# A change to a kernel

A Trainium2 kernel in Tile. Each change is traced through the code before it is run; then its result is given, and at the end why.

## The kernel

This version passes the check below.

~~~python
import itertools
from contextlib import ExitStack
import concourse.bass as bass
import concourse.tile as tile
from concourse import mybir
from concourse._compat import with_exitstack
from concourse.masks import make_identity
F32 = mybir.dt.float32
BF16 = mybir.dt.bfloat16
I32 = mybir.dt.int32
AF = mybir.ActivationFunctionType
ALU = mybir.AluOpType
AX = mybir.AxisListType
PSUM = bass.MemoryType.PSUM
P = 128
P_ASEM = 0.6
LN_EPS = 1e-5
RMS_EPS = 1e-6
Q_EPS = 1e-5
MAGIC = 12582912.0
RSQRT_SEED = float(0x5F3759DF)
@with_exitstack
def flamingo_gated_kernel(
    ctx: ExitStack,
    tc: tile.TileContext,
    x: bass.AP,
    ctx_t: bass.AP,
    g_x: bass.AP,
    g_f: bass.AP,
    w_att: bass.AP,
    b_att: bass.AP,
    w1t: bass.AP,
    w2t: bass.AP,
    w3t: bass.AP,
    out: bass.AP,
):
    nc = tc.nc
    B, S, D = x.shape
    H = w1t.shape[1]
    TB = S // P
    ND = D // P
    NH = H // P
    G = 2
    NG = B * TB // G
    CHUNKS = [(c, min(512, H - c)) for c in range(0, H, 512)]
    W3S = 3
    TBLK = 6
    const = ctx.enter_context(tc.tile_pool(name="const", bufs=1))
    wpool = ctx.enter_context(tc.tile_pool(name="wpool", bufs=1))
    wst = ctx.enter_context(tc.tile_pool(name="wst", bufs=8))
    xpool = ctx.enter_context(tc.tile_pool(name="xpool", bufs=B))
    s1 = ctx.enter_context(tc.tile_pool(name="s1", bufs=2))
    ff = ctx.enter_context(tc.tile_pool(name="ff", bufs=2))
    small = ctx.enter_context(tc.tile_pool(name="small", bufs=3))
    ps_gu = ctx.enter_context(tc.tile_pool(name="ps_gu", bufs=2, space=PSUM))
    ps_t = ctx.enter_context(tc.tile_pool(name="ps_t", bufs=2, space=PSUM))
    ps_o = ctx.enter_context(tc.tile_pool(name="ps_o", bufs=2, space=PSUM))
    wcols = const.tile([P, 2], F32, name="wcols")
    nc.sync.dma_start(wcols, w_att.rearrange("o (k p) -> p (o k)", p=P))
    gates = const.tile([P, 3], F32, name="gates")
    for i, src in enumerate((g_x, g_f, b_att)):
        nc.sync.dma_start(gates[:, i : i + 1], src.partition_broadcast(P))
    ctx_sb = const.tile([P, B * S], F32, name="ctx_sb")
    nc.sync.dma_start(ctx_sb, ctx_t)
    xs = []
    for b in range(B):
        xb = xpool.tile([P, TB, D], F32, tag="x", name=f"x_{b}")
        xs.append(xb)
    for b in range(2):
        nc.sync.dma_start(xs[b], x[b].rearrange("(t p) d -> p t d", p=P))
    def load_w12(src, tag):
        tiles = []
        for k in range(ND):
            t = wst.tile([P, H], F32, tag="wst", name=f"{tag}_{k}")
            (nc.scalar if k % 2 else nc.sync).dma_start(t, src[k * P : (k + 1) * P, :])
            tiles.append(t)
        return tiles
    w1f = load_w12(w1t, "w1f")
    w2f = load_w12(w2t, "w2f")
    for b in range(2, B):
        nc.sync.dma_start(xs[b], x[b].rearrange("(t p) d -> p t d", p=P))
    ident = const.tile([P, P], BF16, name="ident")
    make_identity(nc, ident)
    ones = const.tile([P, P], F32, name="ones")
    nc.vector.memset(ones, 1.0)
    wj = const.tile([P, P], F32, name="wj")
    nc.vector.tensor_scalar(wj, ones, wcols[:, 1:2], None, ALU.mult)
    gt = const.tile([P, 2], F32, name="gt")
    nc.scalar.activation(gt, gates[:, 0:2], AF.Tanh)
    c_sig = const.tile([P, 1], F32, name="c_sig")
    nc.vector.tensor_scalar(c_sig, gt[:, 0:1], 0.5 * P_ASEM, None, ALU.mult)
    c_adj = const.tile([P, 1], F32, name="c_adj")
    nc.vector.tensor_scalar(c_adj, gt[:, 0:1], 1.0 - P_ASEM, None, ALU.mult)
    def rsqrt(w, n, tag):
        sh = small.tile([P, n], I32, tag=f"{tag}_sh", name=f"{tag}_sh")
        nc.vector.tensor_scalar(sh, w.bitcast(I32), 1, None, ALU.logical_shift_right)
        y = small.tile([P, n], F32, tag=f"{tag}_y", name=f"{tag}_y")
        nc.vector.tensor_scalar(y.bitcast(I32), sh, -1.0, RSQRT_SEED, ALU.mult, ALU.add)
        p = small.tile([P, n], F32, tag=f"{tag}_p", name=f"{tag}_p")
        for _ in range(3):
            nc.vector.scalar_tensor_tensor(p, y, -0.5, y, ALU.mult, ALU.mult)
            nc.vector.tensor_tensor(p, p, w, ALU.mult)
            nc.vector.scalar_tensor_tensor(y, p, 1.5, y, ALU.add, ALU.mult)
        return y
    def ternary(parts, dsts, n_elem, tag):
        n = len(parts)
        acc = small.tile([P, n], F32, tag="w_acc", name=f"{tag}_acc")
        for i, w in enumerate(parts):
            junk = s1.tile([P, W3S * D], BF16, tag="junk", name=f"{tag}_junk_{i}", bufs=1)
            nc.scalar.activation(
                junk[:, : w.shape[1]], w, AF.Abs, accum_out=acc[:, i : i + 1]
            )
        tot = ps_o.tile([P, 512], F32, tag="po", name=f"{tag}_tot")
        nc.tensor.matmul(tot[:, :n], ones, acc, start=True, stop=True)
        mean = const.tile([P, 1], F32, name=f"{tag}_mean")
        nc.vector.tensor_reduce(mean, tot[:, :n], AX.X, ALU.add)
        nc.vector.tensor_scalar(mean, mean, 1.0 / n_elem, Q_EPS, ALU.mult, ALU.max)
        inv = const.tile([P, 1], F32, name=f"{tag}_inv")
        nc.vector.reciprocal(inv, mean)
        for i, (w, dst) in enumerate(zip(parts, dsts)):
            nc.vector.tensor_scalar(w, w, inv, 1.0, ALU.mult, ALU.min)
            nc.vector.tensor_scalar(w, w, -1.0, MAGIC, ALU.max, ALU.add)
            if i % 2:
                nc.gpsimd.tensor_scalar(dst, w, -MAGIC, 1.0, ALU.add, ALU.mult)
            else:
                nc.scalar.activation(dst, w, AF.Copy, bias=-MAGIC)
        return mean
    w1q = wpool.tile([P, ND, H], BF16, name="w1q")
    w2q = wpool.tile([P, ND, H], BF16, name="w2q")
    w3q = wpool.tile([P, NH, D], BF16, name="w3q")
    a1 = const.tile([P, B * TB], F32, name="a1")
    a2 = const.tile([P, B * TB], F32, name="a2")
    d1 = const.tile([P, B * TB], F32, name="d1")
    hts = {}
    def stage1(b):
        xb = xs[b]
        pj = ps_o.tile([P, 512], F32, tag="po", name=f"pj_{b}")
        nc.tensor.matmul(pj[:, :S], wj, ctx_sb[:, b * S : (b + 1) * S], start=True, stop=True)
        pi = ps_o.tile([P, 512], F32, tag="po", name=f"pi_{b}")
        for t in range(TB):
            o = b * S + t * P
            nc.tensor.matmul(
                pi[:, t : t + 1], ctx_sb[:, o : o + P], wcols[:, 0:1], start=True, stop=True
            )
        si = small.tile([P, TB], F32, tag="si", name=f"si_{b}")
        nc.vector.tensor_scalar(si, pi[:, :TB], gates[:, 2:3], 0.5, ALU.add, ALU.mult)
        def stats(tag):
            mv = small.tile([P, TB, 2], F32, tag=f"{tag}_mv", name=f"{tag}_mv_{b}")
            for t in range(TB):
                st = small.tile([P, 6], F32, tag=f"{tag}_st", name=f"{tag}_st_{b}_{t}")
                nc.vector.bn_stats(st, xb[:, t, :])
                nc.vector.bn_aggr(mv[:, t, :], st)
            return mv
        mv = stats("l1")
        w = small.tile([P, TB], F32, tag="l1_w", name=f"l1_w_{b}")
        nc.vector.tensor_scalar(w, mv[:, :, 1], LN_EPS, None, ALU.add)
        rstd = rsqrt(w, TB, "l1")
        sc = small.tile([P, TB], F32, tag="sc", name=f"sc_{b}")
        nc.vector.tensor_scalar(sc, rstd, c_adj, None, ALU.mult)
        sh = small.tile([P, TB], F32, tag="sh", name=f"sh_{b}")
        nc.vector.scalar_tensor_tensor(sh, mv[:, :, 0], -1.0, sc, ALU.mult, ALU.mult)
        nc.vector.tensor_scalar(sh, sh, c_sig, None, ALU.add)
        nc.vector.tensor_scalar(sc, sc, 1.0, None, ALU.add)
        for t in range(TB):
            th = s1.tile([P, S], F32, tag="th", name=f"th_{b}_{t}")
            nc.scalar.activation(th, pj[:, :S], AF.Tanh, bias=si[:, t : t + 1], scale=0.5)
            nc.gpsimd.tensor_scalar(
                xb[:, t, :], xb[:, t, :], sc[:, t : t + 1], sh[:, t : t + 1], ALU.mult, ALU.add
            )
            nc.vector.scalar_tensor_tensor(
                xb[:, t, :], th, c_sig, xb[:, t, :], ALU.mult, ALU.add
            )
            yield
        mv2 = stats("l2")
        nm = small.tile([P, TB], F32, tag="nm", name=f"nm_{b}")
        nc.vector.tensor_scalar(nm, mv2[:, :, 0], -1.0, None, ALU.mult)
        w2 = small.tile([P, TB], F32, tag="l2_w", name=f"l2_w_{b}")
        nc.vector.tensor_scalar(w2, mv2[:, :, 1], LN_EPS, RMS_EPS, ALU.add, ALU.mult)
        nc.vector.tensor_tensor(w2, w2, mv2[:, :, 1], ALU.add)
        r = rsqrt(w2, TB, "l2")
        xc = s1.tile([P, TB, D], F32, tag="xc", name=f"xc_{b}", bufs=1)
        am = small.tile([P, TB], F32, tag="am", name=f"am_{b}")
        for t in range(TB):
            nc.scalar.activation(
                xc[:, t, :], xb[:, t, :], AF.Identity, bias=nm[:, t : t + 1], scale=1.0
            )
        nc.vector.tensor_reduce(am, xc, AX.X, ALU.max, apply_absolute_value=True)
        qs = quant_scales(am, r, TB, "q1", d1[:, b * TB : (b + 1) * TB])
        yield
        ht = s1.tile([P, ND, S], BF16, tag="ht", name=f"ht_{b}")
        for t in range(TB):
            nc.gpsimd.tensor_scalar(
                xc[:, t, :], xc[:, t, :], qs[:, t : t + 1], MAGIC, ALU.mult, ALU.add
            )
            q = s1.tile([P, D], BF16, tag="q1", name=f"q1_{b}_{t}")
            nc.vector.tensor_scalar(q, xc[:, t, :], MAGIC, None, ALU.subtract)
            pt = ps_t.tile([P, TBLK, P], BF16, tag="pt", name=f"pt1_{b}_{t}")
            for k in range(ND):
                nc.tensor.transpose(pt[:, k, :], q[:, k * P : (k + 1) * P], ident)
            nc.scalar.copy(ht[:, :, t * P : (t + 1) * P], pt[:, :ND, :])
            yield
        hts[b] = ht
    def quant_scales(am, r, n, tag, deq):
        c = small.tile([P, n], F32, tag=f"{tag}_c", name=f"{tag}_c")
        nc.vector.tensor_tensor(c, am, r, ALU.mult)
        nc.vector.tensor_scalar(c, c, Q_EPS, None, ALU.max)
        nc.vector.tensor_scalar(deq, c, 1.0 / 127.0, None, ALU.mult)
        qs = small.tile([P, n], F32, tag=f"{tag}_qs", name=f"{tag}_qs")
        nc.vector.reciprocal(qs, c)
        nc.vector.scalar_tensor_tensor(qs, qs, 127.0, r, ALU.mult, ALU.mult)
        return qs
    def dequant1(b, m1, m2):
        cols = slice(b * TB, (b + 1) * TB)
        nc.vector.tensor_scalar(a1[:, cols], d1[:, cols], m1, None, ALU.mult)
        nc.vector.tensor_scalar(a2[:, cols], d1[:, cols], m2, None, ALU.mult)
    quantised = {}
    def ffn_in(g):
        am = small.tile([P, G], F32, tag="f_am", name=f"f_am_{g}")
        ss = small.tile([P, G], F32, tag="f_ss", name=f"f_ss_{g}")
        tt = ff.tile([P, G, H], F32, tag="t", name=f"t_{g}")
        for j in range(G):
            n = g * G + j
            b, t = divmod(n, TB)
            ht = hts[b]
            for c, (c0, cn) in enumerate(CHUNKS):
                pg = ps_gu.tile([P, 512], F32, tag="pg", name=f"pg_{n}_{c}")
                pu = ps_gu.tile([P, 512], F32, tag="pu", name=f"pu_{n}_{c}")
                for k in range(ND):
                    lhs = ht[:, k, t * P : (t + 1) * P]
                    for po, wq in ((pg, w1q), (pu, w2q)):
                        nc.tensor.matmul(
                            po[:, :cn], lhs, wq[:, k, c0 : c0 + cn],
                            start=(k == 0), stop=(k == ND - 1),
                        )
                sl = ff.tile([P, 512], F32, tag="sl", name=f"sl_{n}_{c}", bufs=3)
                nc.scalar.activation(sl[:, :cn], pg[:, :cn], AF.Silu, scale=a1[:, n : n + 1])
                nc.vector.scalar_tensor_tensor(
                    tt[:, j, c0 : c0 + cn], pu[:, :cn], a2[:, n : n + 1], sl[:, :cn],
                    ALU.mult, ALU.mult,
                )
            sq = ff.tile([P, H], BF16, tag="sq", name=f"sq_{n}", bufs=1)
            nc.scalar.activation(sq, tt[:, j, :], AF.Square, accum_out=ss[:, j : j + 1])
            nc.vector.tensor_reduce(
                am[:, j : j + 1], tt[:, j, :], AX.X, ALU.max, apply_absolute_value=True
            )
            yield
        w = small.tile([P, G], F32, tag="f_w", name=f"f_w_{g}")
        nc.vector.tensor_scalar(w, ss, 1.0 / H, RMS_EPS, ALU.mult, ALU.add)
        r = rsqrt(w, G, "f")
        dq = small.tile([P, G], F32, tag="f_dq", name=f"f_dq_{g}")
        qs = quant_scales(am, r, G, "q2", dq)
        q = ff.tile([P, G, H], BF16, tag="q2", name=f"q2_{g}")
        for j in range(G):
            nc.gpsimd.tensor_scalar(
                tt[:, j, :], tt[:, j, :], qs[:, j : j + 1], MAGIC, ALU.mult, ALU.add
            )
            nc.gpsimd.tensor_scalar(q[:, j, :], tt[:, j, :], -MAGIC, 1.0, ALU.add, ALU.mult)
        quantised[g] = q, dq
        yield
    def ffn_out(g, c_out):
        q, dq = quantised.pop(g)
        nc.vector.tensor_scalar(dq, dq, c_out, None, ALU.mult)
        for j in range(G):
            n = g * G + j
            b, t = divmod(n, TB)
            qt = ff.tile([P, NH, P], BF16, tag="qt", name=f"qt_{n}")
            for f0 in range(0, NH, TBLK):
                fn = min(TBLK, NH - f0)
                pt = ps_t.tile([P, TBLK, P], BF16, tag="pt", name=f"pt2_{n}_{f0}")
                for f in range(fn):
                    nc.tensor.transpose(
                        pt[:, f, :], q[:, j, (f0 + f) * P : (f0 + f + 1) * P], ident
                    )
                if f0 == 0:
                    nc.scalar.copy(qt[:, f0 : f0 + fn, :], pt[:, :fn, :])
                else:
                    nc.vector.tensor_copy(qt[:, f0 : f0 + fn, :], pt[:, :fn, :])
            po = ps_o.tile([P, 512], F32, tag="po", name=f"po_{n}")
            for f in range(NH):
                nc.tensor.matmul(
                    po[:, :D], qt[:, f, :], w3q[:, f, :], start=(f == 0), stop=(f == NH - 1)
                )
            xt = xs[b][:, t, :]
            nc.vector.scalar_tensor_tensor(
                xt, po[:, :D], dq[:, j : j + 1], xt, ALU.mult, ALU.add
            )
            nc.sync.dma_start(out[b, t * P : (t + 1) * P, :], xt)
            yield
    def run(*steps):
        left = list(steps)
        while left:
            left = [s for s in left if next(s, left) is not left]
    run(stage1(0))
    run(stage1(1))
    m1 = ternary(w1f, [w1q[:, k, :] for k in range(ND)], D * H, "w1")
    m2 = ternary(w2f, [w2q[:, k, :] for k in range(ND)], D * H, "w2")
    dequant1(0, m1, m2)
    dequant1(1, m1, m2)
    w3f, w3d = [], []
    for i, f0 in enumerate(range(0, NH, W3S)):
        fn = min(W3S, NH - f0)
        t = wst.tile([P, W3S * D], F32, tag="wst", name=f"w3f_{f0}")
        tv = t[:, : fn * D]
        nc.sync.dma_start(
            tv.rearrange("p (f d) -> p f d", d=D),
            w3t[f0 * P : (f0 + fn) * P, :].rearrange("(f p) d -> p f d", p=P),
        )
        w3f.append(tv)
        w3d.append(w3q[:, f0 : f0 + fn, :].rearrange("p f d -> p (f d)"))
    per = TB // G
    c_out = const.tile([P, 1], F32, name="c_out")
    for g in range(NG):
        b = g // per + 2
        if b < B and g % per == 0:
            later = stage1(b)
        run(ffn_in(g), itertools.islice(later, TB + 1 if b < B else 0))
        if g == 0:
            m3 = ternary(w3f, w3d, D * H, "w3")
            nc.vector.tensor_tensor(c_out, m3, gt[:, 1:2], ALU.mult)
        else:
            run(ffn_out(g - 1, c_out))
        if b < B and g % per == per - 1:
            run(later)
            dequant1(b, m1, m2)
    run(ffn_out(NG - 1, c_out))
_OUT = ((4, 512, 512), "float32")
def kernel(**inputs):
    import numpy as _np
    import concourse.bacc as _bacc
    import concourse.tile as _tile
    from concourse import mybir as _mybir
    from concourse.bass_utils import run_bass_kernel_spmd as _run
    c = inputs["ctx_512"]
    given = {
        "x": inputs["x"],
        "ctx_t": _np.asarray(c).reshape(-1, c.shape[-1]).T,
        "g_xattn": inputs["g_xattn"],
        "g_ffn": inputs["g_ffn"],
        "w_att": inputs["L0_xattn_W"],
        "b_att": inputs["L0_xattn_b"],
        "w1t": _np.asarray(inputs["L0_ffn_w1"]).T,
        "w2t": _np.asarray(inputs["L0_ffn_w2"]).T,
        "w3t": _np.asarray(inputs["L0_ffn_w3"]).T,
    }
    nc = _bacc.Bacc("TRN2", target_bir_lowering=False, num_devices=1)
    arrays, args = {}, []
    for name, a in given.items():
        a = _np.ascontiguousarray(a)
        arrays[f"in_{name}_dram"] = a
        args.append(
            nc.dram_tensor(
                f"in_{name}_dram", a.shape, _mybir.dt.from_np(a.dtype), kind="ExternalInput"
            ).ap()
        )
    shape, dtype = _OUT
    args.append(
        nc.dram_tensor(
            "out_0_dram", shape, _mybir.dt.from_np(_np.dtype(dtype)), kind="ExternalOutput"
        ).ap()
    )
    with _tile.TileContext(nc) as tc:
        flamingo_gated_kernel(tc, *args)
    r = _run(nc, [arrays], core_ids=[0])
    return r.results[0]["out_0_dram"]
~~~

## The check

Each version is built for the chip and then run in the instruction-level simulator with its race detector on. The run must end, and the outputs must be finite and agree with the reference within bounds. A version can fail by a data race, a semaphore race, a deadlock, NaN or inf, wrong values, a read of memory that it has not written, or a refusal by the build. The simulator fills memory that was never written with NaN and refuses most reads of bytes that still belong to an earlier tile. Tile gives a tile its slot at its first write; tiles of one tag take their slots in the order in which the code first writes them, while other ready work may be reordered; a deadlock over slots is found when the kernel is built. The race detector takes semaphore waits and drains, with what follows from them, as order. Queue order serves between TensorE's matmuls and transposes, except in the row-tile case below; on another engine it does not order a compute instruction's write after an earlier compute instruction's read, whatever the distance. It also counts as data races, when nothing orders them, two engines on one PSUM bank and 32-partition quadrant, reads included; two matmuls from different row tiles of one tiling mode into one bank and quadrant; and two Pool instructions in which different Q7 cores both read or both write the same 16 partitions, the cores being counted from each operand's start partition. A wait on an engine's compute instruction covers its earlier compute instructions. Most reads of SBUF or PSUM bytes last written under another tensor's name are refused, padding included.

## Change 1, to the kernel above

~~~diff
--- before.py
+++ after.py
@@ -1,4 +1,3 @@
-import itertools
 from contextlib import ExitStack
 import concourse.bass as bass
 import concourse.tile as tile
@@ -6,8 +5,9 @@
 from concourse._compat import with_exitstack
 from concourse.masks import make_identity
 F32 = mybir.dt.float32
+F16 = mybir.dt.float16
 BF16 = mybir.dt.bfloat16
-I32 = mybir.dt.int32
+I16 = mybir.dt.int16
 AF = mybir.ActivationFunctionType
 ALU = mybir.AluOpType
 AX = mybir.AxisListType
@@ -17,8 +17,10 @@
 LN_EPS = 1e-5
 RMS_EPS = 1e-6
 Q_EPS = 1e-5
-MAGIC = 12582912.0
-RSQRT_SEED = float(0x5F3759DF)
+CLIP1 = Q_EPS * (LN_EPS * RMS_EPS) ** 0.5
+CLIP2 = Q_EPS * RMS_EPS**0.5
+M16 = 1536.0
+MAGIC16 = 12582912.0 + float(0x6600)
 @with_exitstack
 def flamingo_gated_kernel(
     ctx: ExitStack,
@@ -36,293 +38,584 @@
 ):
     nc = tc.nc
     B, S, D = x.shape
+    C = ctx_t.shape[0]
     H = w1t.shape[1]
     TB = S // P
+    NT = B * TB
     ND = D // P
     NH = H // P
-    G = 2
-    NG = B * TB // G
     CHUNKS = [(c, min(512, H - c)) for c in range(0, H, 512)]
     W3S = 3
-    TBLK = 6
+    act, dve, pool, pe, sp = nc.scalar, nc.vector, nc.gpsimd, nc.tensor, nc.sync
     const = ctx.enter_context(tc.tile_pool(name="const", bufs=1))
     wpool = ctx.enter_context(tc.tile_pool(name="wpool", bufs=1))
-    wst = ctx.enter_context(tc.tile_pool(name="wst", bufs=8))
     xpool = ctx.enter_context(tc.tile_pool(name="xpool", bufs=B))
+    big = ctx.enter_context(tc.tile_pool(name="big", bufs=12))
     s1 = ctx.enter_context(tc.tile_pool(name="s1", bufs=2))
     ff = ctx.enter_context(tc.tile_pool(name="ff", bufs=2))
-    small = ctx.enter_context(tc.tile_pool(name="small", bufs=3))
+    small = ctx.enter_context(tc.tile_pool(name="small", bufs=4))
     ps_gu = ctx.enter_context(tc.tile_pool(name="ps_gu", bufs=2, space=PSUM))
-    ps_t = ctx.enter_context(tc.tile_pool(name="ps_t", bufs=2, space=PSUM))
     ps_o = ctx.enter_context(tc.tile_pool(name="ps_o", bufs=2, space=PSUM))
-    wcols = const.tile([P, 2], F32, name="wcols")
-    nc.sync.dma_start(wcols, w_att.rearrange("o (k p) -> p (o k)", p=P))
-    gates = const.tile([P, 3], F32, name="gates")
-    for i, src in enumerate((g_x, g_f, b_att)):
-        nc.sync.dma_start(gates[:, i : i + 1], src.partition_broadcast(P))
-    ctx_sb = const.tile([P, B * S], F32, name="ctx_sb")
-    nc.sync.dma_start(ctx_sb, ctx_t)
-    xs = []
+    ctx.enter_context(tc.manual_schedule())
+    row = const.tile([1, 2 * C + 3], F32, name="row")
+    act.dma_start(row[:, : 2 * C], w_att)
+    for i, src in enumerate((b_att, g_x, g_f)):
+        act.dma_start(row[:, 2 * C + i : 2 * C + i + 1], src.rearrange("(o n) -> o n", o=1))
+    xs, ctxs = [], {}
     for b in range(B):
-        xb = xpool.tile([P, TB, D], F32, tag="x", name=f"x_{b}")
-        xs.append(xb)
-    for b in range(2):
-        nc.sync.dma_start(xs[b], x[b].rearrange("(t p) d -> p t d", p=P))
+        xs.append(xpool.tile([P, TB, D], F32, tag="x", name=f"x_{b}"))
+    def load_x(b, t0, n):
+        sp.dma_start(
+            xs[b][:, t0 : t0 + n, :],
+            x[b, t0 * P : (t0 + n) * P, :].rearrange("(t p) d -> p t d", p=P),
+        )
+    def load_ctx(b):
+        ctxs[b] = s1.tile([P, S], F32, tag="ctx", name=f"ctx_{b}", bufs=B)
+        sp.dma_start(ctxs[b], ctx_t[:, b * S : (b + 1) * S])
     def load_w12(src, tag):
         tiles = []
         for k in range(ND):
-            t = wst.tile([P, H], F32, tag="wst", name=f"{tag}_{k}")
-            (nc.scalar if k % 2 else nc.sync).dma_start(t, src[k * P : (k + 1) * P, :])
-            tiles.append(t)
+            t = big.tile([P, W3S * D], F32, tag="big", name=f"{tag}_{k}")
+            sp.dma_start(t[:, :H], src[k * P : (k + 1) * P, :])
+            tiles.append(t[:, :H])
         return tiles
+    load_x(0, 0, 2)
+    load_ctx(0)
+    load_x(0, 2, 2)
     w1f = load_w12(w1t, "w1f")
     w2f = load_w12(w2t, "w2f")
+    load_ctx(1)
+    load_x(1, 0, 2)
+    load_x(1, 2, 2)
+    load_ctx(2)
+    load_ctx(3)
+    w3f = []
+    for f0 in range(0, NH, W3S):
+        fn = min(W3S, NH - f0)
+        t = big.tile([P, W3S * D], F32, tag="big", name=f"w3f_{f0}")
+        sp.dma_start(
+            t[:, : fn * D].rearrange("p (f d) -> p f d", d=D),
+            w3t[f0 * P : (f0 + fn) * P, :].rearrange("(f p) d -> p f d", p=P),
+        )
+        w3f.append(t[:, : fn * D])
     for b in range(2, B):
-        nc.sync.dma_start(xs[b], x[b].rearrange("(t p) d -> p t d", p=P))
-    ident = const.tile([P, P], BF16, name="ident")
+        load_x(b, 0, 2)
+        load_x(b, 2, 2)
+    ones = const.tile([P, P], F32, name="ones")
+    dve.memset(ones, 1.0)
+    mhalf = const.tile([P, TB], F32, name="mhalf")
+    dve.memset(mhalf, -0.5)
+    ident = const.tile([P, P], F16, name="ident")
     make_identity(nc, ident)
-    ones = const.tile([P, P], F32, name="ones")
-    nc.vector.memset(ones, 1.0)
-    wj = const.tile([P, P], F32, name="wj")
-    nc.vector.tensor_scalar(wj, ones, wcols[:, 1:2], None, ALU.mult)
+    warm = const.tile([P, 1], F32, name="warm")
+    act.activation(warm, ones[:, 0:1], AF.Tanh)
+    bc = ps_o.tile([P, 512], F32, tag="po", name="bc")
+    wj_ps, wi_ps, par_ps = bc[:, :P], bc[:, P : P + 1], bc[:, P + 1 : P + 4]
+    pe.matmul(wi_ps, row[:, :C], ones[0:1, 0:1], start=True, stop=True)
+    pe.matmul(wj_ps, row[:, C : 2 * C], ones[0:1, :], start=True, stop=True)
+    pe.matmul(par_ps, ones[0:1, :], row[:, 2 * C :], start=True, stop=True)
+    wc = const.tile([P, P + 4], F32, name="wc")
+    dve.tensor_copy(wc, bc[:, : P + 4])
+    wj, wi = wc[:, :P], wc[:, P : P + 1]
+    b_c, gates = wc[:, P + 1 : P + 2], wc[:, P + 2 : P + 4]
     gt = const.tile([P, 2], F32, name="gt")
-    nc.scalar.activation(gt, gates[:, 0:2], AF.Tanh)
+    act.activation(gt, gates, AF.Tanh)
     c_sig = const.tile([P, 1], F32, name="c_sig")
-    nc.vector.tensor_scalar(c_sig, gt[:, 0:1], 0.5 * P_ASEM, None, ALU.mult)
+    dve.tensor_scalar(c_sig, gt[:, 0:1], 0.5 * P_ASEM, None, ALU.mult)
     c_adj = const.tile([P, 1], F32, name="c_adj")
-    nc.vector.tensor_scalar(c_adj, gt[:, 0:1], 1.0 - P_ASEM, None, ALU.mult)
-    def rsqrt(w, n, tag):
-        sh = small.tile([P, n], I32, tag=f"{tag}_sh", name=f"{tag}_sh")
-        nc.vector.tensor_scalar(sh, w.bitcast(I32), 1, None, ALU.logical_shift_right)
+    dve.tensor_scalar(c_adj, gt[:, 0:1], 1.0 - P_ASEM, None, ALU.mult)
+    n_adj = const.tile([P, 1], F32, name="n_adj")
+    dve.tensor_scalar(n_adj, gt[:, 0:1], P_ASEM - 1.0, None, ALU.mult)
+    def newton(eng, r, y, w, n, tag):
+        p = small.tile([P, n], F32, tag=f"{tag}_p", name=f"{tag}_p")
+        eng.tensor_tensor(p, y, y, ALU.mult)
+        eng.tensor_tensor(p, p, w, ALU.mult)
+        eng.tensor_scalar(p, p, -0.5, 1.5, ALU.mult, ALU.add)
+        eng.tensor_tensor(r, y, p, ALU.mult)
+    def rsqrt(eng, w, n, tag):
         y = small.tile([P, n], F32, tag=f"{tag}_y", name=f"{tag}_y")
-        nc.vector.tensor_scalar(y.bitcast(I32), sh, -1.0, RSQRT_SEED, ALU.mult, ALU.add)
-        p = small.tile([P, n], F32, tag=f"{tag}_p", name=f"{tag}_p")
-        for _ in range(3):
-            nc.vector.scalar_tensor_tensor(p, y, -0.5, y, ALU.mult, ALU.mult)
-            nc.vector.tensor_tensor(p, p, w, ALU.mult)
-            nc.vector.scalar_tensor_tensor(y, p, 1.5, y, ALU.add, ALU.mult)
-        return y
-    def ternary(parts, dsts, n_elem, tag):
-        n = len(parts)
-        acc = small.tile([P, n], F32, tag="w_acc", name=f"{tag}_acc")
-        for i, w in enumerate(parts):
-            junk = s1.tile([P, W3S * D], BF16, tag="junk", name=f"{tag}_junk_{i}", bufs=1)
-            nc.scalar.activation(
-                junk[:, : w.shape[1]], w, AF.Abs, accum_out=acc[:, i : i + 1]
-            )
+        pool.tensor_tensor(y, w, mhalf[:, :n], ALU.pow)
+        r = small.tile([P, n], F32, tag=f"{tag}_r", name=f"{tag}_r")
+        newton(eng, r, y, w, n, tag)
+        return r
+    junk = const.tile([P, W3S * D], BF16, name="junk")
+    def w_abs(acc, i, w):
+        act.activation(junk[:, : w.shape[1]], w, AF.Abs, accum_out=acc[:, i : i + 1])
+    def w_mean(acc, n, n_elem, tag):
         tot = ps_o.tile([P, 512], F32, tag="po", name=f"{tag}_tot")
-        nc.tensor.matmul(tot[:, :n], ones, acc, start=True, stop=True)
+        pe.matmul(tot[:, :n], ones, acc, start=True, stop=True)
         mean = const.tile([P, 1], F32, name=f"{tag}_mean")
-        nc.vector.tensor_reduce(mean, tot[:, :n], AX.X, ALU.add)
-        nc.vector.tensor_scalar(mean, mean, 1.0 / n_elem, Q_EPS, ALU.mult, ALU.max)
+        dve.tensor_reduce(mean, tot[:, :n], AX.X, ALU.add)
+        dve.tensor_scalar(mean, mean, 1.0 / n_elem, Q_EPS, ALU.mult, ALU.max)
         inv = const.tile([P, 1], F32, name=f"{tag}_inv")
-        nc.vector.reciprocal(inv, mean)
-        for i, (w, dst) in enumerate(zip(parts, dsts)):
-            nc.vector.tensor_scalar(w, w, inv, 1.0, ALU.mult, ALU.min)
-            nc.vector.tensor_scalar(w, w, -1.0, MAGIC, ALU.max, ALU.add)
-            if i % 2:
-                nc.gpsimd.tensor_scalar(dst, w, -MAGIC, 1.0, ALU.add, ALU.mult)
-            else:
-                nc.scalar.activation(dst, w, AF.Copy, bias=-MAGIC)
-        return mean
-    w1q = wpool.tile([P, ND, H], BF16, name="w1q")
-    w2q = wpool.tile([P, ND, H], BF16, name="w2q")
-    w3q = wpool.tile([P, NH, D], BF16, name="w3q")
-    a1 = const.tile([P, B * TB], F32, name="a1")
-    a2 = const.tile([P, B * TB], F32, name="a2")
-    d1 = const.tile([P, B * TB], F32, name="d1")
-    hts = {}
-    def stage1(b):
-        xb = xs[b]
+        dve.reciprocal(inv, mean)
+        return mean, inv
+    def w_round(eng, w, inv):
+        k = s1.tile([P, W3S * D], I16, tag="wk", name="wk", bufs=3)[:, : w.shape[1]]
+        if eng is act:
+            act.activation(k, w, AF.Copy, scale=inv)
+        else:
+            eng.tensor_scalar(k, w, inv, 1.0, ALU.mult, ALU.mult)
+        return k
+    def w_clip(dst, k):
+        dve.tensor_scalar(dst, k, 1.0, -1.0, ALU.min, ALU.max)
+    w1q = wpool.tile([P, ND, H], F16, name="w1q")
+    w2q = wpool.tile([P, ND, H], F16, name="w2q")
+    w3q = wpool.tile([P, NH, D], F16, name="w3q")
+    w3d = [
+        w3q[:, f0 : min(f0 + W3S, NH), :].rearrange("p f d -> p (f d)")
+        for f0 in range(0, NH, W3S)
+    ]
+    NTT = [P, NT]
+    a1 = const.tile(NTT, F32, name="a1")
+    a2 = const.tile(NTT, F32, name="a2")
+    mv = const.tile([P, NT, 2], F32, name="mv")
+    lnw = const.tile(NTT, F32, name="lnw")
+    lny = const.tile(NTT, F32, name="lny")
+    sc = const.tile(NTT, F32, name="sc")
+    sh = const.tile(NTT, F32, name="sh")
+    ysum = const.tile(NTT, F32, name="ysum")
+    nm = const.tile(NTT, F32, name="nm")
+    am1 = const.tile(NTT, F32, name="am1")
+    c1 = const.tile(NTT, F32, name="c1")
+    qs1 = const.tile(NTT, F32, name="qs1")
+    vsum = const.tile(NTT, F32, name="vsum")
+    d1 = const.tile(NTT, F32, name="d1")
+    sis, pjs, ths, hts, q1s = {}, {}, {}, {}, {}
+    def col(v, n):
+        return v[:, n : n + 1]
+    def scores(b, keep):
         pj = ps_o.tile([P, 512], F32, tag="po", name=f"pj_{b}")
-        nc.tensor.matmul(pj[:, :S], wj, ctx_sb[:, b * S : (b + 1) * S], start=True, stop=True)
+        pe.matmul(pj[:, :S], wj, ctxs[b], start=True, stop=True)
         pi = ps_o.tile([P, 512], F32, tag="po", name=f"pi_{b}")
         for t in range(TB):
-            o = b * S + t * P
-            nc.tensor.matmul(
-                pi[:, t : t + 1], ctx_sb[:, o : o + P], wcols[:, 0:1], start=True, stop=True
+            pe.matmul(
+                pi[:, t : t + 1], ctxs[b][:, t * P : (t + 1) * P], wi, start=True, stop=True
             )
-        si = small.tile([P, TB], F32, tag="si", name=f"si_{b}")
-        nc.vector.tensor_scalar(si, pi[:, :TB], gates[:, 2:3], 0.5, ALU.add, ALU.mult)
-        def stats(tag):
-            mv = small.tile([P, TB, 2], F32, tag=f"{tag}_mv", name=f"{tag}_mv_{b}")
-            for t in range(TB):
-                st = small.tile([P, 6], F32, tag=f"{tag}_st", name=f"{tag}_st_{b}_{t}")
-                nc.vector.bn_stats(st, xb[:, t, :])
-                nc.vector.bn_aggr(mv[:, t, :], st)
-            return mv
-        mv = stats("l1")
-        w = small.tile([P, TB], F32, tag="l1_w", name=f"l1_w_{b}")
-        nc.vector.tensor_scalar(w, mv[:, :, 1], LN_EPS, None, ALU.add)
-        rstd = rsqrt(w, TB, "l1")
-        sc = small.tile([P, TB], F32, tag="sc", name=f"sc_{b}")
-        nc.vector.tensor_scalar(sc, rstd, c_adj, None, ALU.mult)
-        sh = small.tile([P, TB], F32, tag="sh", name=f"sh_{b}")
-        nc.vector.scalar_tensor_tensor(sh, mv[:, :, 0], -1.0, sc, ALU.mult, ALU.mult)
-        nc.vector.tensor_scalar(sh, sh, c_sig, None, ALU.add)
-        nc.vector.tensor_scalar(sc, sc, 1.0, None, ALU.add)
-        for t in range(TB):
-            th = s1.tile([P, S], F32, tag="th", name=f"th_{b}_{t}")
-            nc.scalar.activation(th, pj[:, :S], AF.Tanh, bias=si[:, t : t + 1], scale=0.5)
-            nc.gpsimd.tensor_scalar(
-                xb[:, t, :], xb[:, t, :], sc[:, t : t + 1], sh[:, t : t + 1], ALU.mult, ALU.add
+        pjs[b], sis[b] = pj[:, :S], pi[:, :TB]
+        if keep:
+            pjs[b] = s1.tile([P, S], F32, tag="pj", name=f"pjs_{b}", bufs=2)
+            act.activation(pjs[b], pj[:, :S], AF.Copy)
+    def query(b):
+        si = const.tile([P, TB], F32, name=f"si_{b}")
+        dve.tensor_scalar(si, sis[b], b_c, 0.5, ALU.add, ALU.mult)
+        sis[b] = si
+    def tanh(n):
+        b, t = divmod(n, TB)
+        ths[n] = s1.tile([P, D], F32, tag="th", name=f"th_{n}", bufs=TB)
+        act.activation(ths[n], pjs[b], AF.Tanh, bias=sis[b][:, t : t + 1], scale=0.5)
+    def xt(n):
+        return xs[n // TB][:, n % TB, :]
+    def stats(n):
+        st = small.tile([P, 6], F32, tag="st", name=f"st_{n}")
+        dve.bn_stats(st, xt(n))
+        dve.bn_aggr(mv[:, n, :], st)
+    def norm_a(eng, n0, n):
+        cols = slice(n0, n0 + n)
+        eng.tensor_scalar(lnw[:, cols], mv[:, cols, 1], LN_EPS, 1.0, ALU.add, ALU.mult)
+        pool.tensor_tensor(lny[:, cols], lnw[:, cols], mhalf[:, :n], ALU.pow)
+    def norm_b(eng, n0, n):
+        cols = slice(n0, n0 + n)
+        r = small.tile([P, n], F32, tag=f"l_r{n}", name=f"l_r_{n0}")
+        newton(eng, r, lny[:, cols], lnw[:, cols], n, f"l{n}")
+        eng.tensor_scalar(sc[:, cols], r, c_adj, 1.0, ALU.mult, ALU.add)
+        eng.tensor_tensor(sh[:, cols], r, mv[:, cols, 0], ALU.mult)
+        eng.tensor_scalar(sh[:, cols], sh[:, cols], n_adj, c_sig, ALU.mult, ALU.add)
+    def scale_x(eng, n):
+        eng.tensor_scalar(xt(n), xt(n), col(sc, n), col(sh, n), ALU.mult, ALU.add)
+    def add_att(n):
+        dve.scalar_tensor_tensor(
+            xt(n), ths[n], c_sig, xt(n), ALU.mult, ALU.add, accum_out=col(ysum, n)
+        )
+    def mean_y(eng, n0, n):
+        cols = slice(n0, n0 + n)
+        eng.tensor_scalar(nm[:, cols], ysum[:, cols], -1.0 / D, 1.0, ALU.mult, ALU.mult)
+    def centre(eng, n):
+        if eng is act:
+            act.activation(ths[n], xt(n), AF.Identity, bias=col(nm, n), scale=1.0)
+        else:
+            eng.tensor_scalar(ths[n], xt(n), col(nm, n), 1.0, ALU.add, ALU.mult)
+    def absmax1(n):
+        dve.tensor_reduce(col(am1, n), ths[n], AX.X, ALU.max, apply_absolute_value=True)
+    def scale1(n0, n):
+        cols = slice(n0, n0 + n)
+        dve.tensor_scalar(c1[:, cols], am1[:, cols], CLIP1, 1.0 / 127.0, ALU.max, ALU.mult)
+        dve.reciprocal(qs1[:, cols], c1[:, cols])
+    def square1(n):
+        act.activation(
+            junk[:, :D], xt(n), AF.Square, bias=col(nm, n), scale=1.0, accum_out=col(vsum, n)
+        )
+    def dequant1(n0, n):
+        cols = slice(n0, n0 + n)
+        vw = small.tile([P, n], F32, tag=f"vw{n}", name=f"vw_{n0}")
+        pool.tensor_scalar(
+            vw, vsum[:, cols], (1.0 + RMS_EPS) / D, LN_EPS * RMS_EPS, ALU.mult, ALU.add
+        )
+        r = rsqrt(pool, vw, n, f"v{n}")
+        pool.tensor_tensor(d1[:, cols], c1[:, cols], r, ALU.mult)
+    def by_mean(dst, m, n0, n):
+        cols = slice(n0, n0 + n)
+        pool.tensor_scalar(dst[:, cols], d1[:, cols], m, 1.0, ALU.mult, ALU.mult)
+    def quant1_pe(n):
+        b, t = divmod(n, TB)
+        if t == 0:
+            hts[b] = s1.tile([P, TB, ND, P], F16, tag="ht", name=f"ht_{b}")
+        pool.tensor_scalar(ths[n], ths[n], col(qs1, n), MAGIC16, ALU.mult, ALU.add)
+        q = ths[n].bitcast(F16).rearrange("p (d h) -> p d h", h=2)[:, :, 0]
+        pt = ps_o.tile([P, 512], F32, tag="po", name=f"pt_{n}").bitcast(F16)
+        for k in range(ND):
+            pe.transpose(pt[:, k * P : (k + 1) * P], q[:, k * P : (k + 1) * P], ident)
+        return pt[:, : ND * P]
+    def unload1(eng, n, pt):
+        b, t = divmod(n, TB)
+        dst = hts[b][:, t, :, :].rearrange("p k n -> p (k n)")
+        if eng is act:
+            act.activation(dst, pt, AF.Copy, bias=-M16)
+        else:
+            dve.tensor_scalar(dst, pt, M16, None, ALU.subtract)
+    def round1(n):
+        b, t = divmod(n, TB)
+        if t == 0:
+            q1s[b] = s1.tile([P, TB, D], I16, tag="q1", name=f"q1_{b}", bufs=1)
+        pool.tensor_scalar(q1s[b][:, t, :], ths[n], col(qs1, n), 1.0, ALU.mult, ALU.mult)
+    def turn1(b, t0, n):
+        if t0 == 0:
+            hts[b] = s1.tile([P, TB, ND, P], F16, tag="ht", name=f"ht_{b}")
+            q1s[b, 0] = s1.tile([P, TB, ND, P], I16, tag="q1t", name=f"q1t_{b}", bufs=1)
+        sp.dma_start_transpose(
+            q1s[b, 0][:, t0 : t0 + n].rearrange("p t k n -> p (t k) n"),
+            q1s[b][:, t0 : t0 + n, :].rearrange("p t d -> p (t d)"),
+        )
+    def widen1(b, t0, n):
+        dve.tensor_copy(
+            hts[b][:, t0 : t0 + n].rearrange("p t k n -> p (t k n)"),
+            q1s[b, 0][:, t0 : t0 + n].rearrange("p t k n -> p (t k n)"),
+        )
+    gus, tts, fq, pos = {}, {}, {}, {}
+    f_am = const.tile(NTT, F32, name="f_am")
+    f_c = const.tile(NTT, F32, name="f_c")
+    f_qs = const.tile(NTT, F32, name="f_qs")
+    f_ss = const.tile(NTT, F32, name="f_ss")
+    f_w = const.tile(NTT, F32, name="f_w")
+    f_dq = const.tile(NTT, F32, name="f_dq")
+    c_out = const.tile([P, 1], F32, name="c_out")
+    def product(ns, wq, tag):
+        for n in ns:
+            gus[tag, n] = ps_gu.tile([P, 3 * 512], F32, tag="gu", name=f"{tag}_{n}")
+        for k in range(ND):
+            for n in ns:
+                b, t = divmod(n, TB)
+                for c0, cn in CHUNKS:
+                    pe.matmul(
+                        gus[tag, n][:, c0 : c0 + cn], hts[b][:, t, k, :],
+                        wq[:, k, c0 : c0 + cn], start=(k == 0), stop=(k == ND - 1),
+                    )
+    def gate(*ns):
+        product(ns, w1q, "pg")
+    def up(*ns):
+        product(ns, w2q, "pu")
+    def silu(n):
+        tts[n] = big.tile([P, W3S * D], F32, tag="big", name=f"t_{n}")[:, :H]
+        act.activation(tts[n], gus.pop(("pg", n))[:, :H], AF.Silu, scale=col(a1, n))
+    def times_up(n):
+        dve.scalar_tensor_tensor(
+            tts[n], gus.pop(("pu", n))[:, :H], col(a2, n), tts[n], ALU.mult, ALU.mult
+        )
+    def absmax2(n):
+        dve.tensor_reduce(col(f_am, n), tts[n], AX.X, ALU.max, apply_absolute_value=True)
+        dve.tensor_scalar(col(f_c, n), col(f_am, n), CLIP2, 1.0 / 127.0, ALU.max, ALU.mult)
+        dve.reciprocal(col(f_qs, n), col(f_c, n))
+    def square2(n):
+        act.activation(junk[:, :H], tts[n], AF.Square, accum_out=col(f_ss, n))
+    def round2(n):
+        fq[n] = ff.tile([P, H], I16, tag="q", name=f"q_{n}")
+        pool.tensor_scalar(fq[n], tts.pop(n), col(f_qs, n), 1.0, ALU.mult, ALU.mult)
+    def turn2(n):
+        q = fq[n]
+        fq[n] = ff.tile([P, NH, P], I16, tag="qtk", name=f"qtk_{n}")
+        sp.dma_start_transpose(fq[n], q)
+    def widen2(n):
+        k = fq[n]
+        fq[n] = ff.tile([P, NH, P], F16, tag="qt", name=f"qt_{n}")
+        dve.tensor_copy(fq[n].rearrange("p f n -> p (f n)"), k.rearrange("p f n -> p (f n)"))
+    def dequant2(n0, n):
+        cols = slice(n0, n0 + n)
+        pool.tensor_scalar(f_w[:, cols], f_ss[:, cols], 1.0 / H, RMS_EPS, ALU.mult, ALU.add)
+        r = rsqrt(pool, f_w[:, cols], n, "f")
+        pool.tensor_tensor(f_dq[:, cols], r, f_c[:, cols], ALU.mult)
+        pool.tensor_scalar(f_dq[:, cols], f_dq[:, cols], c_out, 1.0, ALU.mult, ALU.mult)
+    def down(n):
+        qt = fq.pop(n)
+        po = pos[n] = ps_o.tile([P, 512], F32, tag="po", name=f"po_{n}")
+        for f in range(NH):
+            pe.matmul(
+                po[:, :D], qt[:, f, :], w3q[:, f, :], start=(f == 0), stop=(f == NH - 1)
             )
-            nc.vector.scalar_tensor_tensor(
-                xb[:, t, :], th, c_sig, xb[:, t, :], ALU.mult, ALU.add
-            )
-            yield
-        mv2 = stats("l2")
-        nm = small.tile([P, TB], F32, tag="nm", name=f"nm_{b}")
-        nc.vector.tensor_scalar(nm, mv2[:, :, 0], -1.0, None, ALU.mult)
-        w2 = small.tile([P, TB], F32, tag="l2_w", name=f"l2_w_{b}")
-        nc.vector.tensor_scalar(w2, mv2[:, :, 1], LN_EPS, RMS_EPS, ALU.add, ALU.mult)
-        nc.vector.tensor_tensor(w2, w2, mv2[:, :, 1], ALU.add)
-        r = rsqrt(w2, TB, "l2")
-        xc = s1.tile([P, TB, D], F32, tag="xc", name=f"xc_{b}", bufs=1)
-        am = small.tile([P, TB], F32, tag="am", name=f"am_{b}")
-        for t in range(TB):
-            nc.scalar.activation(
-                xc[:, t, :], xb[:, t, :], AF.Identity, bias=nm[:, t : t + 1], scale=1.0
-            )
-        nc.vector.tensor_reduce(am, xc, AX.X, ALU.max, apply_absolute_value=True)
-        qs = quant_scales(am, r, TB, "q1", d1[:, b * TB : (b + 1) * TB])
+    def store(n):
+        b, t = divmod(n, TB)
+        dve.scalar_tensor_tensor(
+            xt(n), pos.pop(n)[:, :D], col(f_dq, n), xt(n), ALU.mult, ALU.add
+        )
+        sp.dma_start(out[b, t * P : (t + 1) * P, :], xt(n))
+    scores(0, False)
+    stats(0)
+    stats(1)
+    norm_a(dve, 0, 2)
+    stats(2)
+    stats(3)
+    norm_a(pool, 2, 2)
+    query(0)
+    tanh(0)
+    tanh(1)
+    norm_b(dve, 0, 2)
+    norm_b(pool, 2, 2)
+    scale_x(dve, 0)
+    add_att(0)
+    scale_x(dve, 1)
+    add_att(1)
+    mean_y(dve, 0, 2)
+    acc1 = const.tile([P, ND], F32, name="acc1")
+    w_abs(acc1, 0, w1f[0])
+    scale_x(pool, 2)
+    scale_x(pool, 3)
+    w_abs(acc1, 1, w1f[1])
+    tanh(2)
+    tanh(3)
+    centre(dve, 0)
+    absmax1(0)
+    centre(dve, 1)
+    absmax1(1)
+    scale1(0, 2)
+    p0 = quant1_pe(0)
+    p1 = quant1_pe(1)
+    w_abs(acc1, 2, w1f[2])
+    w_abs(acc1, 3, w1f[3])
+    add_att(2)
+    add_att(3)
+    mean_y(dve, 2, 2)
+    centre(pool, 2)
+    centre(pool, 3)
+    unload1(dve, 0, p0)
+    unload1(dve, 1, p1)
+    square1(0)
+    absmax1(2)
+    m1, inv1 = w_mean(acc1, ND, D * H, "w1")
+    k0 = w_round(dve, w1f[0], inv1)
+    k1 = w_round(pool, w1f[1], inv1)
+    k2 = w_round(act, w1f[2], inv1)
+    w_clip(w1q[:, 0, :], k0)
+    absmax1(3)
+    scale1(2, 2)
+    square1(1)
+    w_clip(w1q[:, 1, :], k1)
+    w_clip(w1q[:, 2, :], k2)
+    k3 = w_round(pool, w1f[3], inv1)
+    w_clip(w1q[:, 3, :], k3)
+    gate(0, 1)
+    p2 = quant1_pe(2)
+    p3 = quant1_pe(3)
+    dequant1(0, 2)
+    by_mean(a1, m1, 0, 2)
+    acc2 = const.tile([P, ND], F32, name="acc2")
+    w_abs(acc2, 0, w2f[0])
+    unload1(dve, 2, p2)
+    unload1(dve, 3, p3)
+    w_abs(acc2, 1, w2f[1])
+    silu(0)
+    silu(1)
+    gate(2)
+    gate(3)
+    square1(2)
+    square1(3)
+    w_abs(acc2, 2, w2f[2])
+    w_abs(acc2, 3, w2f[3])
+    dequant1(2, 2)
+    by_mean(a1, m1, 2, 2)
+    silu(2)
+    silu(3)
+    stats(4)
+    stats(5)
+    stats(6)
+    stats(7)
+    m2, inv2 = w_mean(acc2, ND, D * H, "w2")
+    norm_a(pool, 4, 4)
+    k0 = w_round(dve, w2f[0], inv2)
+    k1 = w_round(pool, w2f[1], inv2)
+    k2 = w_round(act, w2f[2], inv2)
+    w_clip(w2q[:, 0, :], k0)
+    k3 = w_round(dve, w2f[3], inv2)
+    w_clip(w2q[:, 1, :], k1)
+    w_clip(w2q[:, 3, :], k3)
+    w_clip(w2q[:, 2, :], k2)
+    by_mean(a2, m2, 0, 4)
+    norm_b(pool, 4, 4)
+    scores(1, False)
+    query(1)
+    for n in range(4, 8):
+        tanh(n)
+        scale_x(pool, n)
+    up(0)
+    up(1)
+    times_up(0)
+    up(2)
+    add_att(4)
+    add_att(5)
+    times_up(1)
+    up(3)
+    add_att(6)
+    add_att(7)
+    mean_y(pool, 4, 4)
+    times_up(2)
+    for n in range(4, 8):
+        centre(act, n)
+    absmax1(4)
+    absmax1(5)
+    scale1(4, 2)
+    p4 = quant1_pe(4)
+    p5 = quant1_pe(5)
+    times_up(3)
+    unload1(act, 4, p4)
+    unload1(act, 5, p5)
+    absmax1(6)
+    absmax1(7)
+    scale1(6, 2)
+    p6 = quant1_pe(6)
+    p7 = quant1_pe(7)
+    for n in range(4, 8):
+        square1(n)
+    unload1(act, 6, p6)
+    unload1(act, 7, p7)
+    dequant1(4, 4)
+    by_mean(a1, m1, 4, 4)
+    by_mean(a2, m2, 4, 4)
+    def stage1(b):
+        ns = range(b * TB, (b + 1) * TB)
+        for n in ns:
+            stats(n)
+            tanh(n)
+        norm_a(pool, ns[0], TB)
+        norm_b(pool, ns[0], TB)
         yield
-        ht = s1.tile([P, ND, S], BF16, tag="ht", name=f"ht_{b}")
-        for t in range(TB):
-            nc.gpsimd.tensor_scalar(
-                xc[:, t, :], xc[:, t, :], qs[:, t : t + 1], MAGIC, ALU.mult, ALU.add
-            )
-            q = s1.tile([P, D], BF16, tag="q1", name=f"q1_{b}_{t}")
-            nc.vector.tensor_scalar(q, xc[:, t, :], MAGIC, None, ALU.subtract)
-            pt = ps_t.tile([P, TBLK, P], BF16, tag="pt", name=f"pt1_{b}_{t}")
-            for k in range(ND):
-                nc.tensor.transpose(pt[:, k, :], q[:, k * P : (k + 1) * P], ident)
-            nc.scalar.copy(ht[:, :, t * P : (t + 1) * P], pt[:, :ND, :])
-            yield
-        hts[b] = ht
-    def quant_scales(am, r, n, tag, deq):
-        c = small.tile([P, n], F32, tag=f"{tag}_c", name=f"{tag}_c")
-        nc.vector.tensor_tensor(c, am, r, ALU.mult)
-        nc.vector.tensor_scalar(c, c, Q_EPS, None, ALU.max)
-        nc.vector.tensor_scalar(deq, c, 1.0 / 127.0, None, ALU.mult)
-        qs = small.tile([P, n], F32, tag=f"{tag}_qs", name=f"{tag}_qs")
-        nc.vector.reciprocal(qs, c)
-        nc.vector.scalar_tensor_tensor(qs, qs, 127.0, r, ALU.mult, ALU.mult)
-        return qs
-    def dequant1(b, m1, m2):
-        cols = slice(b * TB, (b + 1) * TB)
-        nc.vector.tensor_scalar(a1[:, cols], d1[:, cols], m1, None, ALU.mult)
-        nc.vector.tensor_scalar(a2[:, cols], d1[:, cols], m2, None, ALU.mult)
-    quantised = {}
-    def ffn_in(g):
-        am = small.tile([P, G], F32, tag="f_am", name=f"f_am_{g}")
-        ss = small.tile([P, G], F32, tag="f_ss", name=f"f_ss_{g}")
-        tt = ff.tile([P, G, H], F32, tag="t", name=f"t_{g}")
-        for j in range(G):
-            n = g * G + j
-            b, t = divmod(n, TB)
-            ht = hts[b]
-            for c, (c0, cn) in enumerate(CHUNKS):
-                pg = ps_gu.tile([P, 512], F32, tag="pg", name=f"pg_{n}_{c}")
-                pu = ps_gu.tile([P, 512], F32, tag="pu", name=f"pu_{n}_{c}")
-                for k in range(ND):
-                    lhs = ht[:, k, t * P : (t + 1) * P]
-                    for po, wq in ((pg, w1q), (pu, w2q)):
-                        nc.tensor.matmul(
-                            po[:, :cn], lhs, wq[:, k, c0 : c0 + cn],
-                            start=(k == 0), stop=(k == ND - 1),
-                        )
-                sl = ff.tile([P, 512], F32, tag="sl", name=f"sl_{n}_{c}", bufs=3)
-                nc.scalar.activation(sl[:, :cn], pg[:, :cn], AF.Silu, scale=a1[:, n : n + 1])
-                nc.vector.scalar_tensor_tensor(
-                    tt[:, j, c0 : c0 + cn], pu[:, :cn], a2[:, n : n + 1], sl[:, :cn],
-                    ALU.mult, ALU.mult,
-                )
-            sq = ff.tile([P, H], BF16, tag="sq", name=f"sq_{n}", bufs=1)
-            nc.scalar.activation(sq, tt[:, j, :], AF.Square, accum_out=ss[:, j : j + 1])
-            nc.vector.tensor_reduce(
-                am[:, j : j + 1], tt[:, j, :], AX.X, ALU.max, apply_absolute_value=True
-            )
-            yield
-        w = small.tile([P, G], F32, tag="f_w", name=f"f_w_{g}")
-        nc.vector.tensor_scalar(w, ss, 1.0 / H, RMS_EPS, ALU.mult, ALU.add)
-        r = rsqrt(w, G, "f")
-        dq = small.tile([P, G], F32, tag="f_dq", name=f"f_dq_{g}")
-        qs = quant_scales(am, r, G, "q2", dq)
-        q = ff.tile([P, G, H], BF16, tag="q2", name=f"q2_{g}")
-        for j in range(G):
-            nc.gpsimd.tensor_scalar(
-                tt[:, j, :], tt[:, j, :], qs[:, j : j + 1], MAGIC, ALU.mult, ALU.add
-            )
-            nc.gpsimd.tensor_scalar(q[:, j, :], tt[:, j, :], -MAGIC, 1.0, ALU.add, ALU.mult)
-        quantised[g] = q, dq
+        for n in ns:
+            scale_x(pool, n)
+            add_att(n)
+        mean_y(pool, ns[0], TB)
         yield
-    def ffn_out(g, c_out):
-        q, dq = quantised.pop(g)
-        nc.vector.tensor_scalar(dq, dq, c_out, None, ALU.mult)
-        for j in range(G):
-            n = g * G + j
-            b, t = divmod(n, TB)
-            qt = ff.tile([P, NH, P], BF16, tag="qt", name=f"qt_{n}")
-            for f0 in range(0, NH, TBLK):
-                fn = min(TBLK, NH - f0)
-                pt = ps_t.tile([P, TBLK, P], BF16, tag="pt", name=f"pt2_{n}_{f0}")
-                for f in range(fn):
-                    nc.tensor.transpose(
-                        pt[:, f, :], q[:, j, (f0 + f) * P : (f0 + f + 1) * P], ident
-                    )
-                if f0 == 0:
-                    nc.scalar.copy(qt[:, f0 : f0 + fn, :], pt[:, :fn, :])
-                else:
-                    nc.vector.tensor_copy(qt[:, f0 : f0 + fn, :], pt[:, :fn, :])
-            po = ps_o.tile([P, 512], F32, tag="po", name=f"po_{n}")
-            for f in range(NH):
-                nc.tensor.matmul(
-                    po[:, :D], qt[:, f, :], w3q[:, f, :], start=(f == 0), stop=(f == NH - 1)
-                )
-            xt = xs[b][:, t, :]
-            nc.vector.scalar_tensor_tensor(
-                xt, po[:, :D], dq[:, j : j + 1], xt, ALU.mult, ALU.add
-            )
-            nc.sync.dma_start(out[b, t * P : (t + 1) * P, :], xt)
-            yield
-    def run(*steps):
-        left = list(steps)
-        while left:
-            left = [s for s in left if next(s, left) is not left]
-    run(stage1(0))
-    run(stage1(1))
-    m1 = ternary(w1f, [w1q[:, k, :] for k in range(ND)], D * H, "w1")
-    m2 = ternary(w2f, [w2q[:, k, :] for k in range(ND)], D * H, "w2")
-    dequant1(0, m1, m2)
-    dequant1(1, m1, m2)
-    w3f, w3d = [], []
-    for i, f0 in enumerate(range(0, NH, W3S)):
-        fn = min(W3S, NH - f0)
-        t = wst.tile([P, W3S * D], F32, tag="wst", name=f"w3f_{f0}")
-        tv = t[:, : fn * D]
-        nc.sync.dma_start(
-            tv.rearrange("p (f d) -> p f d", d=D),
-            w3t[f0 * P : (f0 + fn) * P, :].rearrange("(f p) d -> p f d", p=P),
-        )
-        w3f.append(tv)
-        w3d.append(w3q[:, f0 : f0 + fn, :].rearrange("p f d -> p (f d)"))
-    per = TB // G
-    c_out = const.tile([P, 1], F32, name="c_out")
-    for g in range(NG):
-        b = g // per + 2
-        if b < B and g % per == 0:
-            later = stage1(b)
-        run(ffn_in(g), itertools.islice(later, TB + 1 if b < B else 0))
-        if g == 0:
-            m3 = ternary(w3f, w3d, D * H, "w3")
-            nc.vector.tensor_tensor(c_out, m3, gt[:, 1:2], ALU.mult)
-        else:
-            run(ffn_out(g - 1, c_out))
-        if b < B and g % per == per - 1:
-            run(later)
-            dequant1(b, m1, m2)
-    run(ffn_out(NG - 1, c_out))
+        for n in ns:
+            centre(act, n)
+            absmax1(n)
+        scale1(ns[0], TB)
+        for n in ns:
+            round1(n)
+            square1(n)
+        yield
+        for t in range(0, TB, 2):
+            turn1(b, t, 2)
+        dequant1(ns[0], TB)
+        by_mean(a1, m1, ns[0], TB)
+        by_mean(a2, m2, ns[0], TB)
+        for t in range(0, TB, 2):
+            widen1(b, t, 2)
+        yield
+    def quant2(n):
+        absmax2(n)
+        square2(n)
+        round2(n)
+        turn2(n)
+    acc3 = const.tile([P, len(w3f)], F32, name="acc3")
+    w_abs(acc3, 0, w3f[0])
+    w_abs(acc3, 1, w3f[1])
+    gate(4)
+    silu(4)
+    w_abs(acc3, 2, w3f[2])
+    w_abs(acc3, 3, w3f[3])
+    scores(2, True)
+    query(2)
+    scores(3, True)
+    query(3)
+    up(4)
+    quant2(0)
+    quant2(1)
+    times_up(4)
+    m3, inv3 = w_mean(acc3, len(w3f), D * H, "w3")
+    k0 = w_round(dve, w3f[0], inv3)
+    k1 = w_round(pool, w3f[1], inv3)
+    k2 = w_round(act, w3f[2], inv3)
+    w_clip(w3d[0], k0)
+    k3 = w_round(dve, w3f[3], inv3)
+    w_clip(w3d[1], k1)
+    w_clip(w3d[3], k3)
+    w_clip(w3d[2], k2)
+    pool.tensor_tensor(c_out, m3, gt[:, 1:2], ALU.mult)
+    dequant2(0, 2)
+    gate(5)
+    silu(5)
+    up(5)
+    quant2(2)
+    widen2(0)
+    times_up(5)
+    quant2(3)
+    down(0)
+    dequant2(2, 2)
+    later = stage1(2)
+    next(later)
+    gate(6)
+    silu(6)
+    up(6)
+    quant2(4)
+    widen2(1)
+    times_up(6)
+    store(0)
+    down(1)
+    widen2(2)
+    down(2)
+    quant2(5)
+    store(1)
+    next(later)
+    dequant2(4, 2)
+    gate(7)
+    silu(7)
+    up(7)
+    widen2(3)
+    quant2(6)
+    times_up(7)
+    store(2)
+    down(3)
+    widen2(4)
+    down(4)
+    store(3)
+    next(later)
+    next(later)
+    quant2(7)
+    dequant2(6, 2)
+    done = 5
+    for n in range(8, NT):
+        b, t = divmod(n, TB)
+        if t == 0 and b + 1 < B:
+            later = stage1(b + 1)
+        gate(n)
+        silu(n)
+        up(n)
+        downs = range(done, n - 1)
+        done = n - 1
+        for d in downs:
+            widen2(d)
+            if d == downs[0]:
+                times_up(n)
+                store(d - 1)
+            down(d)
+            if d != downs[0]:
+                store(d - 1)
+        quant2(n)
+        if t % 2:
+            dequant2(n - 1, 2)
+        if b + 1 < B:
+            next(later)
+    store(done - 1)
+    for d in range(done, NT):
+        widen2(d)
+        down(d)
+        store(d)
 _OUT = ((4, 512, 512), "float32")
 def kernel(**inputs):
     import numpy as _np
~~~

### Trace

1. Hunks, in order.
- Header: F16 and I16 replace I32; CLIP1, CLIP2, M16 and MAGIC16 replace the old constants.
- Pools: `wst` and `ps_t` go; `big` (12 slots of 1536 fp32) arrives; `ps_gu` becomes two 3-bank tiles; `ps_o` keeps 2 banks; `manual_schedule` is entered.
- Loads: a `row` tile on partition 0, per-batch `ctx`, x in halves.
- Parameters: broadcast by three K=1 matmuls into `bc`.
- Arithmetic: `pow` plus one Newton step; variance taken by Square; weights rounded through I16; fp16 operands.
- Transposes: PE for batches 0 and 1, DMA transposes for batches 2, 3 and for the FFN.
- The schedule is written out by hand, then a loop runs over tiles 8 to 15.

2. PSUM space: `ps_gu` 2 x 1536 fp32 = 6 banks, `ps_o` 2 x 512 = 2 banks, 8 in all. `gus[tag, n][:, c0 : c0 + cn]` with c0 = 0, 512, 1024 keeps each matmul in one bank. `start=(k == 0)` is the only group in its bank, so no open group is cleared.

3. Broadcast. `wi_ps`: row[:, :C] against ones[0:1, 0:1] gives column P. `wj_ps` gives columns 0..127. `par_ps` gives P+1..P+3 as b_att, g_x, g_f. All share one bank with start=True, but no group is open when the next begins; the Trainium skill's PSUM page says first_mm clears bits, not data. The row tile is 0 for all three. `dve.tensor_copy(wc, bc[:, : P + 4])` reads 132 written columns. `gates = wc[:, P + 2 : P + 4]` is g_x, g_f, as `gt` expects.

4. `po` slots: bc, pj_0, pi_0, pt_0, pt_1, w1_tot, pt_2, pt_3, w2_tot, pj_1, pi_1, pt_4 to pt_7, pj_2, pi_2, pj_3, pi_3, w3_tot, po_0 and on. Does each third tile have an earlier last reader? pt_0 follows `query(0)`, pt_1 follows `tanh(3)`, w1_tot follows `unload1(dve, 0, p0)`, pt_4 and pt_5 follow `query(1)` and the tanh of 7, and pi_3 follows the kept copy of pj_2. po_2 takes po_0's bank after `store(0)`; po_4 takes po_2's after `store(2)`. No cycle.

5. `gu` slots: pg_0, pg_1 are freed by silu(0), silu(1) before gate(2), gate(3). pu_0, pu_1 follow silu(2), silu(3); `up(2)` follows `times_up(0)`, `up(3)` follows `times_up(1)`. gate(4) follows times_up(2). From there gate, silu, up, times_up alternate. In the loop times_up(n) comes inside `downs`, before the next gate. Closed.

6. `big`: four w1f, four w2f, four w3f fill 12. t_0..t_3 need w1f slots, freed by the four `w_round` calls before `silu(0)`; t_4..t_7 need w2f's; t_8 comes after round2(0). `wk` has 3 slots: k3 is written after `w_clip(w1q[:, 0, :], k0)` in each group.

7. `qtk` has 2 slots, and here code order inverts: `quant2(2)` issues turn2(2) before `widen2(0)`, which frees its slot. Is that a cycle? turn2(2) sits on SP; widen2(0) sits on DVE and needs only turn2(0) and a free `qt`. DVE work between is absmax2(2), which does not depend on SP's later work. turn2(3) waits widen2(1); before it on DVE are stats(8..11) and absmax2(4), with loads long queued. round2(4) on Pool waits turn2(2), already released. turn2(4) waits widen2(2), which wants qt_0 freed by down(0). turn2(5) waits widen2(3), after down(1); turn2(6) waits widen2(4), after down(2); turn2(7) waits widen2(5), whose DVE predecessors widen1 need turn1, ahead of turn2(7) on SP. Engine by engine this is acyclic. How the builder handles an instruction awaiting a later release under `manual_schedule` is not printed; some risk stays.

8. Loop. n=8: downs 5, 6; store(4), store(5); turn2(8) after widen2(6). n=9: downs 7, store(6). n=10: down 8, store(7). n=11: store(8), after `dequant2(8, 2)`. n=15: down 13, store(12), dequant2(14, 2). Tail: store(13), then 14 and 15. All 16 are stored once. stage1(3) gets four `next` calls at n = 8..11, so ht_3 exists before gate(12). stage1(2) gets four before gate(8).

9. Slots of `th` (4): th_4 follows p0's transposes; th_8 follows p4's; th_12 follows round1(8). `square1` reads xt, not ths. `q1` and `q1t` (1 each): q1_3 follows turn1 of batch 2, q1t_3 follows widen1 of batch 2. ht_2 is written after up(3), ht_3 after up(7).

10. The bit trick: 12582912.0 is 0x4B400000; adding 0x6600 makes the low half 0x6600 + q. As fp16, 0x6600 is 1536 with spacing 1, so the value is 1536 + q. `h=2 ... [:, :, 0]` takes the low half. The transposes are fp16 in and out, unit step, 128 even, so 2-byte PSUM writes land properly. M16 is subtracted exactly. The bitcast keeps the same tile, so no foreign name is read.

11. Algebra. sh = r * mean * n_adj + c_sig equals the old form. vw = vsum(1+RMS_EPS)/D + LN_EPS*RMS_EPS equals the old w2. d1 = c1 * r and f_dq = r * f_c * c_out match the old deq; the clips are the same threshold moved across r. The conversions to I16 need round-to-nearest; the Trainium skill does not say, and truncation would give wrong values. `accum_out` with ALU.add should give the sum.

12. Operand legality. No Pool instruction touches PSUM: query, w_mean, unload1, times_up and store use DVE or ACT. times_up and store have one PSUM input. DMA transposes are 2-byte and into SBUF, as the DMA page requires, and all from SP, one stream. Every Pool operand starts at partition 0, so cores do not overlap.

13. SBUF, bytes per partition. H is not printed; four w3f parts mean NH 10 to 12. With NH=11 (H=1408): big 73728, wpool 33792, x 32768, s1 8192+9216+8192+4096+8192+4096+4096 = 46080, ff 16896; sum 203264. const rounded to 32: row 1056, ones 512, ident 256, wc 544, junk 3072, mhalf, warm, gt and three columns 192, NT vectors 832+128+384, acc 96, si 128, means 192, c_out 32; total 7424. small: 16 tags x 4 x 32 = 2048. Sum 212736, against about 208 KiB: it fits, but only narrowly. With NH=12 it would not. The `min(W3S, NH - f0)` remainders suggest 11, but the line is absent.

14. Weighing: no printed line yields a race, cycle or unwritten read. The riskiest access is the `qtk` slot reuse in turn2, closed by `widen2` on another engine. Residual risks are the build (space, slot inversion) and I16 rounding. The forecast is a pass.

Verdict before the run: it passes the check (chance of passing: 70 in 100).

### Result

The version passed the check.

## Why change 1 passed

A near version deadlocked:

~~~text
DeadlockException: Deadlock detected!
Tile qtk_7_959 (needed by I-960, InstDmaTransposeAnt from kernel.py::336) is waiting for a slot of tag 'qtk' of pool 'ff' (bufs=2); all of that tag's slots are held by qtk_5_862, qtk_6_922.
If the tiles on a line above must be live at the same time, raise bufs= for their tag or give some of them another tag.
  line 654, in kernel: with _tile.TileContext(nc) as tc:
~~~

From that version to this one:

~~~diff
--- before.py
+++ after.py
@@ -584,8 +584,8 @@
     widen2(4)
     down(4)
-    quant2(7)
     store(3)
     next(later)
     next(later)
+    quant2(7)
     dequant2(6, 2)
     done = 5
~~~

`qtk` has two slots, so `turn2(7)` must wait until `widen2(5)` has read qtk_5. In the code `widen2(5)` comes later, at n = 8 of the loop. That is harmless only if nothing before `widen2(5)` on DVE needs SP work queued behind `turn2(7)`.

The fourth `next(later)` puts two `turn1` transposes on SP and the `widen1` copies that read them on DVE. In the passing version `quant2(7)` follows that call, so `turn1` is ahead of `turn2(7)` on SP. DVE can run `widen1` and then `widen2(5)`, which frees the slot.

The near version calls `quant2(7)` before `store(3)` and both `next(later)` calls. There `turn2(7)` waits for `widen2(5)`, DVE order puts that behind `widen1`, `widen1` waits for `turn1`, and SP order puts `turn1` behind `turn2(7)`. The message matches: qtk_7, needed by I-960, an InstDmaTransposeAnt, waits while qtk_5_862 and qtk_6_922 hold the slots. It names the tiles; the closing edges through `widen1` and `turn1` follow from the code.

The message does not state the deciding rule; the code and the two outcomes fit it: under `manual_schedule` without `engines=`, as here, each engine keeps the written order, and a slot wait must not depend on work queued behind the waiter.

The trace in hindsight. The forecast was right. Step 7 decided it: "whose DVE predecessors widen1 need turn1, ahead of turn2(7) on SP" is the edge that the near version reverses.

Step 11 is false in "the clips are the same threshold moved across r". The exact move gives `Q_EPS` times the root of that row's variance term; `CLIP1` and `CLIP2` keep only its zero-variance floor. The absolute maximum is at least the root mean square, so the two part only on rows so near zero that the clip hardly matters.

Step 13's recount of 212736 agrees, just under the limit of about 208 KiB, but it guessed NH = 11, since H is not printed. The pass settles space, the build's handling of a later release, and I16 rounding in the simulator; rounding on a chip was not run.

To carry over. When a hand-written schedule issues a slot-waiting DMA before the code that frees the slot, follow the freeing engine's queue back to that instruction. Check that none of its predecessors needs a DMA queued behind the waiting one.
